# A change to a kernel

A Trainium2 kernel in Tile for eight cores. Each change is traced through the code before it is run; then its result is given, and at the end why.

## The kernel

This version passes the check below.

~~~python
import numpy as np
import ml_dtypes
import concourse.bass as bass
from concourse import mybir
F32 = mybir.dt.float32
BF16 = mybir.dt.bfloat16
ALU = mybir.AluOpType
ACTF = mybir.ActivationFunctionType
AX = mybir.AxisListType
G8 = [list(range(8))]
NEG = -100000.0
CAP = 245.0
EPS_LN = 1e-5
EPS_RMS = 1e-6
C_MS, C_TRI, C_VAL = 0, 49, 177
C_N = 178
def input_shard_spec():
    r = ("core_a", "core_b", "hbm")
    return {
        "x": (r, None, None, None),
        "L0_ffn_w13": (r, None, None),
        "L0_ffn_w2": (r, None, None),
        "L0_ffn_norm_w": (r, None),
    }
def _consts():
    c = np.zeros((128, C_N), np.float32)
    valid = np.zeros(128, bool)
    order = np.full(128, -1)
    for b in range(2):
        for t in range(49):
            valid[64 * b + t] = True
            order[64 * b + t] = 49 * b + t
    for b in range(2):
        for a in range(64):
            for k in range(49):
                c[64 * b + a, C_MS + k] = 0.0 if (k <= a or a >= 49) else NEG
    for t1 in range(128):
        for t in range(128):
            if valid[t1] and valid[t] and order[t1] < order[t]:
                c[t1, C_TRI + t] = 1.0
    c[:, C_VAL] = valid
    return c.astype(ml_dtypes.bfloat16)
def _sel():
    c = np.zeros((7, 7, 128), np.float32)
    for jj, j in enumerate([0, 2, 4, 6, 1, 3, 5]):
        for i in range(7):
            for b in range(2):
                c[jj, i, 64 * b + 7 * i + j] = 1.0
    return c.reshape(7, -1).astype(ml_dtypes.bfloat16)
def kernel(tc, ins, outs):
    nc = tc.nc
    out = outs[0]
    cst_d = nc.inline_tensor(_consts(), name="kconsts")
    id_d = nc.inline_tensor(np.eye(128, dtype=np.float32).astype(ml_dtypes.bfloat16), name="kident")
    sel_d = nc.inline_tensor(_sel(), name="ksel")
    rt = np.zeros((8, 8), np.float32)
    for p in range(8):
        rt[p, :p] = 1.0
    rank_d = nc.inline_tensor(rt, name="krank")
    ET = mybir.EngineType
    with tc.tile_pool(name="sb", bufs=1) as sb, tc.tile_pool(
        name="ps", bufs=1, space=bass.MemoryType.PSUM
    ) as ps, tc.manual_schedule(engines={ET.PE, ET.DVE, ET.Activation, ET.SP}):
        def bank(i, shape, dt, name):
            return ps.tile(shape, dt, name=name, tag="b%d" % i)
        X = sb.tile([84, 8, 7, 16], BF16, name="X")
        X2 = sb.tile([84, 7, 8, 16], BF16, name="X2")
        cwn = sb.tile([96, 2, 768], BF16, name="cwn")
        identt = sb.tile([128, 128], BF16, name="identt")
        selt = sb.tile([7, 7, 128], BF16, name="selt")
        cst = sb.tile([128, C_N], BF16, name="cst")
        w13n = sb.tile([128, 8, 192], BF16, name="w13n")
        w2n = sb.tile([96, 2, 512], BF16, name="w2n")
        nwn = sb.tile([1, 192], BF16, name="nwn")
        posn = sb.tile([7, 7, 192], BF16, name="posn")
        cbn = sb.tile([1, 192], BF16, name="cbn")
        wq = [sb.tile([97, 2, 768], BF16, name="wq%d" % i) for i in range(3)]
        wo = sb.tile([128, 6, 192], BF16, name="wo")
        bo = sb.tile([1, 192], BF16, name="bo")
        gwn = sb.tile([8, 192], BF16, name="gwn")
        rankrow = sb.tile([1, 8], F32, name="rankrow")
        def load_w(eng, i, c):
            W = ins["L0_attn_W_" + "QKV"[i]]
            eng.dma_start(
                out=wq[i][0:96, c, :].rearrange("p (h m) -> p h m", h=12),
                in_=W[:, 96 * c:96 * c + 96, :].rearrange("h d m -> d h m"),
            )
        def load_b(eng, i):
            eng.dma_start(
                out=wq[i][96:97, 1, :],
                in_=ins["L0_attn_b_" + "QKV"[i]][:, :].rearrange("(o h) m -> o (h m)", o=1),
            )
        nc.sync.dma_start(
            out=X[:].rearrange("p a b c -> p (a b c)"),
            in_=ins["x"][:, :, :, :].rearrange("b c (i y) w -> (b c i) (y w)", i=14),
        )
        nc.sync.dma_start(out=identt[:], in_=id_d[:, :])
        pv = ins["L0_tok_pos_table"][:, :]
        for jp, (j0, nj) in enumerate(((0, 4), (4, 3))):
            for ip, (i0, ni) in enumerate(((0, 4), (1, 3))):
                src = bass.AP(
                    tensor=pv.tensor,
                    offset=pv.offset + (ip * 4 * 32 + jp * 4) * 192,
                    ap=[[9 * 192, nj], [9 * 32 * 192, ni], [1, 192]],
                )
                (nc.sync, nc.gpsimd)[jp].dma_start(out=posn[j0:j0 + nj, i0:7:2, :], in_=src)
        nc.scalar.dma_start(
            out=cwn[:],
            in_=ins["L0_tok_conv_w"][:, :, :, :].rearrange("(c p) i a b -> p c (i a b)", c=2),
        )
        nc.scalar.dma_start(out=selt[:].rearrange("a b c -> a (b c)"), in_=sel_d[:, :])
        nc.scalar.dma_start(out=cbn[:], in_=ins["L0_tok_conv_b"][:].unsqueeze(0))
        nc.scalar.dma_start(
            out=w13n[:], in_=ins["L0_ffn_w13"][0, :, :].rearrange("(p c) d -> p c d", c=8)
        )
        load_w(nc.scalar, 0, 0)
        load_w(nc.scalar, 0, 1)
        nc.sync.dma_start(out=nwn[:], in_=ins["L0_ffn_norm_w"][:, :])
        load_w(nc.sync, 1, 0)
        load_w(nc.sync, 1, 1)
        load_b(nc.gpsimd, 0)
        load_b(nc.gpsimd, 1)
        nc.gpsimd.dma_start(out=cst[:], in_=cst_d[:, :])
        load_b(nc.gpsimd, 2)
        nc.gpsimd.dma_start(out=gwn[:], in_=ins["L0_ffn_gate_w"][:, :])
        nc.gpsimd.dma_start(out=bo[:], in_=ins["L0_attn_b_O"][:].unsqueeze(0))
        nc.sync.dma_start(
            out=w2n[:], in_=ins["L0_ffn_w2"][0, :, :].rearrange("(c p) h -> p c h", p=96)
        )
        load_w(nc.sync, 2, 0)
        load_w(nc.sync, 2, 1)
        nc.sync.dma_start(
            out=wo[:],
            in_=ins["L0_attn_W_O"][:, :, :].rearrange("(p two) m d -> (two m) p d", two=2),
        )
        pid = nc.sync.partition_id()
        nc.sync.dma_start(out=rankrow[:], in_=rank_d[bass.ds(pid, 1), :])
        nc.scalar.preload_act_table(ACTF.Exp)
        ident = identt[:]
        ones = sb.tile([128, 128], BF16, name="ones")
        onesf = sb.tile([1, 128], F32, name="onesf")
        mhalf = sb.tile([128, 1], F32, name="mhalf")
        phalf = sb.tile([128, 1], F32, name="phalf")
        pT = sb.tile([128, 6, 128], BF16, name="pT")
        xTh = sb.tile([97, 2, 113], BF16, name="xTh")
        xTl = sb.tile([96, 2, 113], BF16, name="xTl")
        identf = sb.tile([128, 128], F32, name="identf")
        identc = identf[:].rearrange("p (b t) -> p b t", b=2)[:, :, 0:49]
        diag = sb.tile([128, 2, 49], F32, name="diag")
        hc = sb.tile([128, 192], F32, name="hc")
        zTf = sb.tile([96, 2, 128], F32, name="zTf")
        zTh = sb.tile([128, 6, 128], BF16, name="zTh")
        zTl = sb.tile([128, 6, 128], BF16, name="zTl")
        Pf = sb.tile([128, 12, 64], F32, name="Pf")
        V = sb.tile([128, 2, 6, 64], F32, name="V")
        act = [sb.tile([128, 4, 128], BF16, name="act%d" % i) for i in range(2)]
        nc.vector.memset(ones[:], 1.0)
        nc.vector.memset(pT[:], 0.0)
        nc.vector.memset(xTh[:], 0.0)
        nc.vector.memset(xTl[:], 0.0)
        nc.vector.memset(xTh[96:97, :, :], 1.0)
        nc.vector.memset(onesf[:], 1.0)
        nc.vector.memset(mhalf[:], -0.5)
        nc.vector.memset(phalf[:], 0.5)
        nc.gpsimd.memset(Pf[:], 0.0)
        nc.gpsimd.memset(zTh[:], 0.0)
        nc.gpsimd.memset(zTl[:], 0.0)
        nc.gpsimd.memset(zTf[:], 0.0)
        for a in act:
            nc.gpsimd.memset(a[:], 0.0)
        ndum = [0]
        def warm(bk, n, cols=512):
            t = bank(bk, [128, 512], F32, "dm%d" % ndum[0])
            ndum[0] += 1
            for _ in range(n):
                nc.tensor.matmul(
                    t[:, 0:cols], ones[:], ones[:, 0:1].to_broadcast([128, cols]),
                    start=True, stop=True,
                    skip_group_check=True,
                )
        warm(7, 7)
        Xv = X[:].rearrange("p y j x -> p j y x")
        nc.vector.tensor_copy(X2[:], Xv)
        nc.vector.tensor_copy(identf[:], ident)
        xp = bank(2, [128, 7, 84], BF16, "xp")
        for j in range(7):
            nc.tensor.transpose(
                xp[:, j, :], X2[:, j, :, :].rearrange("p y x -> p (y x)"), ident[0:84, 0:84]
            )
        wTs = sb.tile([128, 6, 192], BF16, name="wTs")
        ct = [bank(0, [128, 3, 192], BF16, "cwT0"), bank(1, [128, 3, 192], BF16, "cwT1")]
        for kk in range(6):
            for c in range(2):
                nc.tensor.transpose(
                    ct[kk // 3][:, kk % 3, 96 * c:96 * c + 96],
                    cwn[:, c, 128 * kk:128 * kk + 128],
                    ident[0:96, 0:96],
                )
        for hf in range(2):
            for b in range(2):
                src = xp[:].rearrange("p j (b c i h) -> p b h c i j", b=2, c=3, h=2)[:, b, hf]
                dst = pT[:].rearrange("p (c h) t -> p c h t", h=2)[:, :, hf, 64 * b:64 * b + 49]
                dst = dst.rearrange("p c (i j) -> p c i j", j=7)
                if b == 0:
                    nc.vector.tensor_copy(dst, src)
                else:
                    nc.scalar.copy(dst, src)
        nc.vector.tensor_copy(wTs[:, 0:3, :], ct[0][:])
        nc.scalar.copy(wTs[:, 3:6, :], ct[1][:])
        nws = sb.tile([96, 2], F32, name="nws")
        mine13 = sb.tile([96, 2, 1024], BF16, name="mine13")
        mine2 = sb.tile([128, 4, 192], BF16, name="mine2")
        every13 = sb.tile([96, 8, 2, 1024], BF16, name="every13")
        every2 = sb.tile([128, 8, 4, 192], BF16, name="every2")
        nwp = bank(7, [96, 2], F32, "nwp")
        for c in range(2):
            nc.tensor.matmul(
                nwp[:, c:c + 1], nwn[0:1, 96 * c:96 * c + 96], ones[0:1, 0:1], start=True, stop=True
            )
        w13T = [bank(5 + c, [96, 8, 128], BF16, "w13T%d" % c) for c in range(2)]
        def tr13(c):
            for k in range(8):
                nc.tensor.transpose(w13T[c][:, k, :], w13n[:, k, 96 * c:96 * c + 96], ident)
        def evac13(c):
            src = w13T[c][:].rearrange("p k (g q) -> p g k q", g=2)
            dst = mine13[:, c, :].rearrange("p (g k q) -> p g k q", g=2, k=8)
            return dst, src
        nc.vector.tensor_copy(nws[:], nwp[:])
        warm(7, 2)
        tr13(0)
        tr13(1)
        hp = bank(3, [128, 192], F32, "hp")
        nc.tensor.matmul(hp[:], ones[0:1, :], cbn[:], start=True, stop=False)
        for i in range(7):
            nc.tensor.matmul(hp[:], selt[:, i, :], posn[:, i, :], start=False, stop=False)
        for k in range(6):
            nc.tensor.matmul(hp[:], pT[:, k, :], wTs[:, k, :], start=False, stop=(k == 5))
        for c in range(2):
            d13, s13 = evac13(c)
            nc.scalar.mul(d13, s13, nws[:, c:c + 1])
        h = sb.tile([128, 192], F32, name="h")
        st = sb.tile([128, 6], F32, name="st")
        mv = sb.tile([128, 2], F32, name="mv")
        rstd = sb.tile([128, 1], F32, name="rstd")
        nc.vector.bn_stats(st[:], hp[:])
        nc.vector.bn_aggr(mv[:], st[:])
        nc.vector.tensor_scalar_add(rstd[:], mv[:, 1:2], EPS_LN)
        nc.gpsimd.tensor_tensor(rstd[:], rstd[:], mhalf[:], ALU.pow)
        nc.vector.tensor_scalar(hc[:], hp[:], mv[:, 0:1], None, ALU.subtract)
        nc.vector.tensor_scalar(diag[:], identc, rstd[:], None, ALU.mult)
        nc.scalar.copy(h[:], hp[:])
        warm(4, 3)
        t2 = bank(0, [128, 4, 192], BF16, "w2T")
        for k in range(4):
            for c2 in range(2):
                for c in range(2):
                    nc.tensor.transpose(
                        t2[64 * c2:64 * c2 + 64, k, 96 * c:96 * c + 96],
                        w2n[:, c, 2 * k + c2:512:8], ident[0:96, 0:96],
                    )
        warm(4, 3)
        xTp = bank(7, [96, 2, 98], F32, "xTp")
        for c in range(2):
            nc.tensor.matmul(
                xTp[:, c, :], hc[:, 96 * c:96 * c + 96],
                diag[:].rearrange("p b t -> p (b t)"), start=True, stop=True,
            )
        warm(4, 1)
        nc.scalar.copy(xTh[0:96, :, 0:98], xTp[:])
        nc.scalar.copy(mine2[:], t2[:])
        nc.vector.tensor_tensor(xTl[:, :, 0:98], xTp[:], xTh[0:96, :, 0:98], ALU.subtract)
        xparts = ((xTh, 0, 96), (xTh, 1, 97), (xTl, 0, 96), (xTl, 1, 96))
        qT = sb.tile([128, 6, 98], F32, name="qT")
        kT = sb.tile([128, 6, 98], F32, name="kT")
        for which, dst, banks in ((0, qT, (1, 5)), (1, kT, (2, 4))):
            ts = [bank(banks[half], [128, 3, 98], F32, "qk%d%d" % (which, half)) for half in range(2)]
            for g in range(2):
                for half in range(2):
                    for p3 in range(3):
                        p = 3 * half + p3
                        for i in (2 * g, 2 * g + 1):
                            xs, c, K = xparts[i]
                            nc.tensor.matmul(
                                ts[half][:, p3, :], wq[which][0:K, c, 128 * p:128 * p + 128],
                                xs[0:K, c, 0:98],
                                start=(i == 0 and p3 == 0), stop=(i == 3), skip_group_check=True,
                            )
            d0, d1 = dst[:, 0:3, :], dst[:, 3:6, :]
            if which == 0:
                nc.vector.tensor_scalar_mul(d0, ts[0][:], 0.125)
                nc.scalar.mul(d1, ts[1][:], 0.125)
            else:
                nc.vector.tensor_copy(d0, ts[0][:])
                nc.scalar.copy(d1, ts[1][:])
        maskS = cst[:, C_MS:C_MS + 49].unsqueeze(1).to_broadcast([128, 6, 49])
        negm = sb.tile([128, 2, 6], BF16, name="negm")
        ssum = sb.tile([128, 6, 2], F32, name="ssum")
        rsum = sb.tile([128, 12], F32, name="rsum")
        sc = [bank(3, [128, 6, 49], F32, "sc0"), bank(7, [128, 6, 49], F32, "sc1")]
        for r in range(2):
            nc.tensor.matmul(sc[r][:], ident, maskS, start=True, stop=False, skip_group_check=True)
        warm(6, 1)
        for p in range(6):
            for r in range(2):
                for b in range(2):
                    nc.tensor.matmul(
                        sc[r][64 * b:64 * b + 49, p, :],
                        qT[64 * r:64 * r + 64, p, 49 * b:49 * b + 49],
                        kT[64 * r:64 * r + 64, p, 49 * b:49 * b + 49],
                        start=False, stop=True, skip_group_check=True,
                    )
        for r in range(2):
            nc.vector.tensor_reduce(negm[:, r, :], sc[r][:], axis=AX.X, op=ALU.max, negate=True)
        vb = [bank(b, [128, 6, 64], F32, "v%d" % b) for b in range(2)]
        wv = [wq[2][:, c, :].rearrange("k (p r m) -> k p r m", p=6, r=2) for c in range(2)]
        def vmm(b, i):
            xs, c, K = xparts[i]
            for r in range(2):
                nc.tensor.matmul(
                    vb[b][64 * r:64 * r + 64, :, :], xs[0:K, c, 49 * b:49 * b + 64],
                    wv[c][0:K, :, r, :], start=(i == 0), stop=(i == 3), skip_group_check=True,
                )
        Pv = Pf[:].rearrange("q (p r) k -> q p r k", r=2)
        def fold(r):
            nc.tensor.matmul(
                sc[r][:], ident, negm[:, r, :].unsqueeze(2).to_broadcast([128, 6, 49]),
                start=False, stop=True, skip_group_check=True,
            )
        vmm(0, 0)
        vmm(0, 1)
        fold(0)
        nc.scalar.activation(Pv[:, :, 0, 0:49], sc[0][:], ACTF.Exp)
        vmm(0, 2)
        fold(1)
        nc.scalar.activation(Pv[:, :, 1, 0:49], sc[1][:], ACTF.Exp)
        vmm(0, 3)
        nc.scalar.copy(V[:, 0], vb[0][:])
        for i in range(4):
            vmm(1, i)
        nc.scalar.copy(V[:, 1], vb[1][:])
        nc.vector.tensor_reduce(ssum[:, :, 0], Pv[:, :, 0, 0:49], axis=AX.X, op=ALU.add)
        nc.vector.tensor_reduce(ssum[:, :, 1], Pv[:, :, 1, 0:49], axis=AX.X, op=ALU.add)
        nc.vector.reciprocal(rsum[:], ssum[:].rearrange("q p r -> q (p r)"))
        PTp = [bank(2, [128, 3, 128], F32, "PTp0"), bank(4, [128, 3, 128], F32, "PTp1")]
        PT = sb.tile([128, 6, 2, 49], F32, name="PT")
        for j in range(3):
            nc.vector.tensor_tensor(
                Pf[:, 4 * j:4 * j + 4, 0:49], Pf[:, 4 * j:4 * j + 4, 0:49],
                rsum[:, 4 * j:4 * j + 4].unsqueeze(2).to_broadcast([128, 4, 49]), ALU.mult,
            )
            for p in (2 * j, 2 * j + 1):
                nc.tensor.transpose(
                    PTp[p // 3][:, p % 3, :],
                    Pf[:, 2 * p:2 * p + 2, :].rearrange("q a k -> q (a k)"), identf[:],
                )
        for hf, cp in ((0, nc.scalar.copy), (1, nc.vector.tensor_copy)):
            cp(
                PT[:, 3 * hf:3 * hf + 3],
                PTp[hf][:].rearrange("k p (b t) -> k p b t", b=2)[:, :, :, 0:49],
            )
        gwp = bank(3, [96, 2, 8], BF16, "gwp")
        gwT = sb.tile([96, 2, 8], F32, name="gwT")
        for c in range(2):
            nc.tensor.transpose(gwp[:, c, :], gwn[:, 96 * c:96 * c + 96], ident[0:8, 0:8])
        warm(6, 1)
        with tc.collective(
            replica_groups=G8, shared_outs=[every13[:], every2[:]], sems=2, stream="w"
        ) as cc:
            cc.remote_dma_broadcast_einops(
                every13[:].rearrange("p r c h -> p r (c h)"),
                mine13[:].rearrange("p c h -> p (c h)"),
                remote_sem=cc.sems[0], repeat="R p f -> S p R f",
            )
            cc.remote_dma_broadcast_einops(
                every2[:].rearrange("p r c h -> p r (c h)"),
                mine2[:].rearrange("p c h -> p (c h)"),
                remote_sem=cc.sems[1], repeat="R p f -> S p R f",
            )
            cc.wait_inc(cc.sems[0], 16, acquire=[every13[:]])
            cc.wait_inc(cc.sems[1], 16, acquire=[every2[:]])
        zp = [bank((6, 5)[hf], [128, 3, 2, 49], F32, "zp%d" % hf) for hf in range(2)]
        def zmm(r, p, b, first):
            nc.tensor.matmul(
                zp[p // 3][64 * r:64 * r + 64, p % 3, b, :],
                V[64 * r:64 * r + 49, b, p, :], PT[64 * r:64 * r + 49, p, b, :],
                start=first, stop=True, skip_group_check=True,
            )
        for step in range(2):
            for p3 in range(3):
                for b in range(2):
                    for r in range(2):
                        zmm(r, 3 * (r ^ step) + p3, b, p3 == 0 and b == 0)
            if step == 0:
                at = bank(0, [128, 192], F32, "at")
                nc.tensor.matmul(
                    at[:, 0:64], ones[:], ones[:, 0:64], start=True, stop=False,
                    skip_group_check=True,
                )
        nc.tensor.matmul(
            at[:], ones[0:1, :], bo[:], start=True, stop=False, skip_group_check=True
        )
        nc.tensor.matmul(
            at[:], identf[:], h[:], start=False, stop=False, skip_group_check=True
        )
        nc.vector.tensor_copy(gwT[:], gwp[:])
        for hf in range(2):
            zh = zTh[:, 3 * hf:3 * hf + 3, :].rearrange("m p (b t) -> m p b t", b=2)[:, :, :, 0:49]
            zl = zTl[:, 3 * hf:3 * hf + 3, :].rearrange("m p (b t) -> m p b t", b=2)[:, :, :, 0:49]
            nc.scalar.copy(zh, zp[hf][:])
            nc.vector.tensor_tensor(zl, zp[hf][:], zh, ALU.subtract)
        for hf, zz in ((0, zTh), (1, zTh), (0, zTl), (1, zTl)):
            for p in range(3 * hf, 3 * hf + 3):
                nc.tensor.matmul(
                    at[:], zz[:, p, :], wo[:, p, :], start=False,
                    stop=(zz is zTl and p == 5), skip_group_check=True,
                )
        nc.scalar.preload_act_table(ACTF.Silu)
        warm(2, 7)
        h2 = sb.tile([128, 192], F32, name="h2")
        st2 = sb.tile([128, 6], F32, name="st2")
        mv2 = sb.tile([128, 2], F32, name="mv2")
        va = sb.tile([128, 1], F32, name="va")
        s2 = sb.tile([128, 1], F32, name="s2")
        ve2 = sb.tile([128, 1], F32, name="ve2")
        rve = sb.tile([128, 1], F32, name="rve")
        q2 = sb.tile([128, 1], F32, name="q2")
        invr = sb.tile([128, 1], F32, name="invr")
        zTb = sb.tile([96, 2, 98], BF16, name="zTb")
        nc.vector.bn_stats(st2[:], at[:])
        nc.vector.bn_aggr(mv2[:], st2[:])
        nc.vector.tensor_scalar(
            va[:], mv2[:, 1:2], 1.0 + EPS_RMS / 4, EPS_RMS / 4 * EPS_LN, ALU.mult, ALU.add
        )
        nc.gpsimd.tensor_tensor(s2[:], va[:], mhalf[:], ALU.pow)
        hc2 = sb.tile([128, 192], F32, name="hc2")
        diag2 = sb.tile([128, 2, 49], F32, name="diag2")
        nc.vector.tensor_scalar(hc2[:], at[:], mv2[:, 0:1], None, ALU.subtract)
        nc.vector.tensor_scalar(diag2[:], identc, s2[:], None, ALU.mult)
        nc.scalar.copy(h2[:], at[:])
        nc.vector.tensor_scalar_add(ve2[:], mv2[:, 1:2], EPS_LN)
        nc.vector.reciprocal(rve[:], ve2[:])
        nc.vector.tensor_mul(q2[:], va[:], rve[:])
        nc.gpsimd.tensor_tensor(invr[:], q2[:], phalf[:], ALU.pow)
        z2p = bank(1, [96, 2, 98], F32, "z2p")
        for c in range(2):
            nc.tensor.matmul(
                z2p[:, c, :], hc2[:, 96 * c:96 * c + 96],
                diag2[:].rearrange("p b t -> p (b t)"), start=True, stop=True,
            )
        warm(2, 1)
        nc.vector.tensor_copy(zTb[:], z2p[:])
        nc.scalar.copy(
            zTf[:].rearrange("p c (b t) -> p c b t", b=2)[:, :, :, 0:49],
            z2p[:].rearrange("p c (b t) -> p c b t", b=2),
        )
        lg = bank(7, [128, 8], F32, "lg")
        l = sb.tile([128, 8], F32, name="l")
        mx = sb.tile([128, 8], F32, name="mx")
        sel = sb.tile([128, 8], BF16, name="sel")
        cnt = sb.tile([1, 8], F32, name="cnt")
        cnts = sb.tile([1, 8, 8], F32, name="cnts")
        nb = sb.tile([128, 1], F32, name="nb")
        th = sb.tile([128, 8], F32, name="th")
        wgt = sb.tile([128, 8], F32, name="wgt")
        oc = sb.tile([1, 8, 8], F32, name="oc")
        offs = sb.tile([1, 8], F32, name="offs")
        cw = sb.tile([128, 8], F32, name="cw")
        cs = sb.tile([128, 1], F32, name="cs")
        cz = sb.tile([128, 1], F32, name="cz")
        acc = sb.tile([128, 192], F32, name="acc")
        fin = sb.tile([128, 192], BF16, name="fin")
        sgs = [sb.tile([128, 4, 98], BF16, name="sg%d" % i) for i in range(2)]
        g, u, y = {}, {}, {}
        def gmm(e):
            g[e] = bank((2, 3)[e % 2], [128, 4, 98], F32, "g%d" % e)
            gu(e, g[e], 0)
        def umm(e):
            u[e] = bank((4, 5)[e % 2], [128, 4, 98], F32, "u%d" % e)
            gu(e, u[e], 512)
        def gu(e, dst, h0):
            for k in range(4):
                for c in range(2):
                    nc.tensor.matmul(
                        dst[:, k, :], every13[:, e, c, h0 + 128 * k:h0 + 128 * k + 128],
                        zTb[:, c, :], start=(c == 0), stop=(c == 1),
                    )
        def ymm(e):
            y[e] = bank((6, 0, 1)[e % 3], [128, 192], F32, "y%d" % e)
            for k in range(4):
                nc.tensor.matmul(
                    y[e][:], act[e % 2][:, k, :], every2[:, e, k, :], start=(k == 0), stop=(k == 3)
                )
        def silu(e):
            nc.scalar.activation(sgs[e % 2][:], g[e][:], ACTF.Silu)
        def mul(e):
            nc.vector.tensor_mul(
                act[e % 2][:].rearrange("p k (b t) -> p k b t", b=2)[:, :, :, 0:49],
                sgs[e % 2][:].rearrange("p k (b t) -> p k b t", b=2),
                u[e][:].rearrange("p k (b t) -> p k b t", b=2),
            )
        def comb(e):
            nc.vector.scalar_tensor_tensor(
                (fin if e == 7 else acc)[:], y[e][:], cw[:, e:e + 1], acc[:], ALU.mult, ALU.add
            )
        gmm(0)
        for c in range(2):
            nc.tensor.matmul(lg[:], zTf[:, c, :], gwT[:, c, :], start=(c == 0), stop=(c == 1))
        silu(0)
        umm(0)
        nc.vector.max(mx[:], lg[:])
        nc.vector.tensor_scalar(sel[:], lg[:], mx[:, 1:2], None, ALU.is_ge)
        cntp = bank(6, [1, 8], F32, "cntp")
        nc.tensor.matmul(cntp[:], cst[:, C_VAL:C_VAL + 1], sel[:], start=True, stop=True)
        nc.vector.tensor_copy(cnt[:], cntp[:])
        with tc.collective(replica_groups=G8, shared_outs=[cnts[:]], sems=1, stream="c") as cc:
            cc.remote_dma_broadcast_einops(
                cnts[:], cnt[:], remote_sem=cc.sems[0], repeat="R p f -> S p R f"
            )
            cc.wait_inc(cc.sems[0], 16, acquire=[cnts[:]])
        mul(0)
        gmm(1)
        silu(1)
        umm(1)
        nc.vector.tensor_scalar_mul(l[:], lg[:], invr[:])
        nc.vector.tensor_scalar(nb[:], mx[:, 0:1], mx[:, 1:2], -0.5, ALU.add, ALU.mult)
        nc.vector.tensor_mul(nb[:], nb[:], invr[:])
        nc.scalar.activation(th[:], l[:], ACTF.Tanh, bias=nb[:])
        ymm(0)
        mul(1)
        gmm(2)
        silu(2)
        umm(2)
        nc.vector.tensor_scalar(wgt[:], th[:], 0.5, 0.5, ALU.mult, ALU.add)
        nc.vector.tensor_mul(wgt[:], wgt[:], sel[:])
        ymm(1)
        mul(2)
        nc.vector.tensor_mul(oc[:], cnts[:], rankrow[:].unsqueeze(2).to_broadcast([1, 8, 8]))
        nc.vector.tensor_reduce(
            offs[:], oc[:].rearrange("p r e -> p e r"), axis=AX.X, op=ALU.add
        )
        gmm(3)
        silu(3)
        umm(3)
        posp = bank(7, [128, 8], F32, "posp")
        nc.tensor.matmul(posp[:], cst[:, C_TRI:C_TRI + 128], sel[:], start=True, stop=False)
        nc.tensor.matmul(posp[:], onesf[:], offs[:], start=False, stop=True)
        ymm(2)
        mul(3)
        nc.vector.scalar_tensor_tensor(
            cw[:], posp[:], CAP - 0.5, wgt[:], ALU.is_lt, ALU.mult
        )
        nc.vector.reduce_sum(cs[:], cw[:], axis=AX.X)
        nc.vector.scalar_tensor_tensor(cz[:], cs[:], invr[:], s2[:], ALU.mult, ALU.mult)
        nc.vector.scalar_tensor_tensor(acc[:], hc2[:], cz[:], h2[:], ALU.mult, ALU.add)
        comb(0)
        gmm(4)
        silu(4)
        umm(4)
        ymm(3)
        mul(4)
        comb(1)
        comb(2)
        for e in range(5, 8):
            gmm(e)
            silu(e)
            umm(e)
            ymm(e - 1)
            mul(e)
            comb(e - 2)
        ymm(7)
        comb(6)
        comb(7)
        fall = sb.tile([128, 8, 192], BF16, name="fall")
        with tc.collective(replica_groups=G8, shared_outs=[fall[:]], sems=1, stream="f") as cc:
            cc.remote_dma_broadcast_einops(
                fall[:], fin[:], remote_sem=cc.sems[0], repeat="R p f -> S p R f"
            )
            cc.wait_inc(cc.sems[0], 16, acquire=[fall[:]])
        ov = out[:, :, :].rearrange("(r b) t d -> b t r d", b=2)
        nc.sync.dma_start(out=ov[0], in_=fall[0:49, :, :])
        nc.scalar.dma_start(out=ov[1], in_=fall[64:113, :, :])
~~~

## The check

Each version is built for the chip and then run in the instruction-level simulator with its race detector on. The run must end, and the outputs must be finite and agree with the reference within bounds. A version can fail by a data race, a semaphore race, a deadlock, NaN or inf, wrong values, a read of memory that it has not written, or a refusal by the build. The simulator fills memory that was never written with NaN and refuses most reads of bytes that still belong to an earlier tile. Tile gives a tile its slot at its first write; tiles of one tag take their slots in the order in which the code first writes them, while other ready work may be reordered; a deadlock over slots is found when the kernel is built. The race detector takes semaphore waits and drains, with what follows from them, as order. Queue order serves between TensorE's matmuls and transposes, except in the row-tile case below; on another engine it does not order a compute instruction's write after an earlier compute instruction's read, whatever the distance. It also counts as data races, when nothing orders them, two engines on one PSUM bank and 32-partition quadrant, reads included; two matmuls from different row tiles of one tiling mode into one bank and quadrant; and two Pool instructions in which different Q7 cores both read or both write the same 16 partitions, the cores being counted from each operand's start partition. A wait on an engine's compute instruction covers its earlier compute instructions. Most reads of SBUF or PSUM bytes last written under another tensor's name are refused, padding included.

## Change 1, to the kernel above

~~~diff
--- before.py
+++ after.py
@@ -108,14 +108,15 @@
             out=cwn[:],
             in_=ins["L0_tok_conv_w"][:, :, :, :].rearrange("(c p) i a b -> p c (i a b)", c=2),
         )
+        nc.scalar.preload_act_table(ACTF.Exp)
         nc.scalar.dma_start(out=selt[:].rearrange("a b c -> a (b c)"), in_=sel_d[:, :])
         nc.scalar.dma_start(out=cbn[:], in_=ins["L0_tok_conv_b"][:].unsqueeze(0))
-        nc.scalar.dma_start(
+        nc.sync.dma_start(out=nwn[:], in_=ins["L0_ffn_norm_w"][:, :])
+        nc.sync.dma_start(
             out=w13n[:], in_=ins["L0_ffn_w13"][0, :, :].rearrange("(p c) d -> p c d", c=8)
         )
-        load_w(nc.scalar, 0, 0)
-        load_w(nc.scalar, 0, 1)
-        nc.sync.dma_start(out=nwn[:], in_=ins["L0_ffn_norm_w"][:, :])
+        load_w(nc.sync, 0, 0)
+        load_w(nc.sync, 0, 1)
         load_w(nc.sync, 1, 0)
         load_w(nc.sync, 1, 1)
         load_b(nc.gpsimd, 0)
@@ -135,13 +136,12 @@
         )
         pid = nc.sync.partition_id()
         nc.sync.dma_start(out=rankrow[:], in_=rank_d[bass.ds(pid, 1), :])
-        nc.scalar.preload_act_table(ACTF.Exp)
         ident = identt[:]
         ones = sb.tile([128, 128], BF16, name="ones")
         onesf = sb.tile([1, 128], F32, name="onesf")
         mhalf = sb.tile([128, 1], F32, name="mhalf")
         phalf = sb.tile([128, 1], F32, name="phalf")
-        pT = sb.tile([128, 6, 128], BF16, name="pT")
+        pT = [sb.tile([128, 3, 128], BF16, name="pT%d" % i) for i in range(2)]
         xTh = sb.tile([97, 2, 113], BF16, name="xTh")
         xTl = sb.tile([96, 2, 113], BF16, name="xTl")
         identf = sb.tile([128, 128], F32, name="identf")
@@ -155,7 +155,8 @@
         V = sb.tile([128, 2, 6, 64], F32, name="V")
         act = [sb.tile([128, 4, 128], BF16, name="act%d" % i) for i in range(2)]
         nc.vector.memset(ones[:], 1.0)
-        nc.vector.memset(pT[:], 0.0)
+        for t in pT:
+            nc.vector.memset(t[:], 0.0)
         nc.vector.memset(xTh[:], 0.0)
         nc.vector.memset(xTl[:], 0.0)
         nc.vector.memset(xTh[96:97, :, :], 1.0)
@@ -196,15 +197,11 @@
                     cwn[:, c, 128 * kk:128 * kk + 128],
                     ident[0:96, 0:96],
                 )
-        for hf in range(2):
+        for hf, cp in ((0, nc.vector.tensor_copy), (1, nc.scalar.copy)):
             for b in range(2):
                 src = xp[:].rearrange("p j (b c i h) -> p b h c i j", b=2, c=3, h=2)[:, b, hf]
-                dst = pT[:].rearrange("p (c h) t -> p c h t", h=2)[:, :, hf, 64 * b:64 * b + 49]
-                dst = dst.rearrange("p c (i j) -> p c i j", j=7)
-                if b == 0:
-                    nc.vector.tensor_copy(dst, src)
-                else:
-                    nc.scalar.copy(dst, src)
+                dst = pT[hf][:, :, 64 * b:64 * b + 49].rearrange("p c (i j) -> p c i j", j=7)
+                cp(dst, src)
         nc.vector.tensor_copy(wTs[:, 0:3, :], ct[0][:])
         nc.scalar.copy(wTs[:, 3:6, :], ct[1][:])
         nws = sb.tile([96, 2], F32, name="nws")
@@ -234,7 +231,9 @@
         for i in range(7):
             nc.tensor.matmul(hp[:], selt[:, i, :], posn[:, i, :], start=False, stop=False)
         for k in range(6):
-            nc.tensor.matmul(hp[:], pT[:, k, :], wTs[:, k, :], start=False, stop=(k == 5))
+            nc.tensor.matmul(
+                hp[:], pT[k % 2][:, k // 2, :], wTs[:, k, :], start=False, stop=(k == 5)
+            )
         for c in range(2):
             d13, s13 = evac13(c)
             nc.scalar.mul(d13, s13, nws[:, c:c + 1])
@@ -250,14 +249,6 @@
         nc.vector.tensor_scalar(diag[:], identc, rstd[:], None, ALU.mult)
         nc.scalar.copy(h[:], hp[:])
         warm(4, 3)
-        t2 = bank(0, [128, 4, 192], BF16, "w2T")
-        for k in range(4):
-            for c2 in range(2):
-                for c in range(2):
-                    nc.tensor.transpose(
-                        t2[64 * c2:64 * c2 + 64, k, 96 * c:96 * c + 96],
-                        w2n[:, c, 2 * k + c2:512:8], ident[0:96, 0:96],
-                    )
         warm(4, 3)
         xTp = bank(7, [96, 2, 98], F32, "xTp")
         for c in range(2):
@@ -267,12 +258,11 @@
             )
         warm(4, 1)
         nc.scalar.copy(xTh[0:96, :, 0:98], xTp[:])
-        nc.scalar.copy(mine2[:], t2[:])
         nc.vector.tensor_tensor(xTl[:, :, 0:98], xTp[:], xTh[0:96, :, 0:98], ALU.subtract)
         xparts = ((xTh, 0, 96), (xTh, 1, 97), (xTl, 0, 96), (xTl, 1, 96))
         qT = sb.tile([128, 6, 98], F32, name="qT")
         kT = sb.tile([128, 6, 98], F32, name="kT")
-        for which, dst, banks in ((0, qT, (1, 5)), (1, kT, (2, 4))):
+        for which, dst, banks in ((0, qT, (0, 1)), (1, kT, (2, 4))):
             ts = [bank(banks[half], [128, 3, 98], F32, "qk%d%d" % (which, half)) for half in range(2)]
             for g in range(2):
                 for half in range(2):
@@ -338,6 +328,14 @@
         for i in range(4):
             vmm(1, i)
         nc.scalar.copy(V[:, 1], vb[1][:])
+        t2 = bank(5, [128, 4, 192], BF16, "w2T")
+        for k in range(4):
+            for c2 in range(2):
+                for c in range(2):
+                    nc.tensor.transpose(
+                        t2[64 * c2:64 * c2 + 64, k, 96 * c:96 * c + 96],
+                        w2n[:, c, 2 * k + c2:512:8], ident[0:96, 0:96],
+                    )
         nc.vector.tensor_reduce(ssum[:, :, 0], Pv[:, :, 0, 0:49], axis=AX.X, op=ALU.add)
         nc.vector.tensor_reduce(ssum[:, :, 1], Pv[:, :, 1, 0:49], axis=AX.X, op=ALU.add)
         nc.vector.reciprocal(rsum[:], ssum[:].rearrange("q p r -> q (p r)"))
@@ -363,6 +361,7 @@
         for c in range(2):
             nc.tensor.transpose(gwp[:, c, :], gwn[:, 96 * c:96 * c + 96], ident[0:8, 0:8])
         warm(6, 1)
+        nc.scalar.copy(mine2[:], t2[:])
         with tc.collective(
             replica_groups=G8, shared_outs=[every13[:], every2[:]], sems=2, stream="w"
         ) as cc:
~~~

### Trace

1. The diff, in order.
   - `preload_act_table(ACTF.Exp)` moves up to just behind the `cwn` load on the scalar queue.
   - The loads of `w13n` and `wq[0]` move from scalar to sync, and the line of `nwn` moves up above them.
   - `pT` [128,6,128] becomes two tiles `pT0`, `pT1` of [128,3,128], each with a DVE memset.
   - The copies out of `xp` (bank 2) are dealt by `hf` instead of by `b`: DVE takes hf 0, ACT takes hf 1.
   - The `hp` matmuls read `pT[k % 2][:, k // 2, :]`.
   - The `w2T` transposes and the copy to `mine2` leave their early places.
   - The q banks go from (1, 5) to (0, 1).
   - `w2T` becomes bank 5, written after `vmm(1, i)`; `mine2` is copied just before the "w" collective.

2. Moved loads. Does any consumer rely on the old queue? `w13n` is read by `tr13`, `wq[0]` by the q matmuls, `nwn` by the `nwp` matmuls. Each is an ordinary tile with one DMA write per region, issued before its reader in the code. Tile derives the wait from the tile access, not from the issuing queue. The Trainium skill's DMA page says the same queue is not a substitute for waiting on the completion semaphore; no two of these loads overlap in bytes (`wq[0][0:96, c, :]` for c = 0, 1, and row 96 of c = 1 from `load_b`). Sync and scalar are both hardware-descriptor queues, and none of these loads casts BF16 inputs in a way the old queue allowed and the new one does not. Closed.

3. Preload. Exp is requested earlier on ACT, and no other preload stands between it and the Exp activations until Silu, which keeps its place. It touches no tile that the diff changes. Closed.

4. Index map of `pT`. The old view was `"p (c h) t -> p c h t"` with h=2, so k = 2c + h. New: h = k % 2, c = k // 2.
   - k=0: pT0 slot 0.
   - k=3: pT1 slot 1, old (c=1, h=1).
   - k=5: pT1 slot 2, old (c=2, h=1).
   The pairing with `wTs[:, k, :]` stays the same.

5. Shapes of the copy. `src` for b, hf is [128, c=3, i=7, j=7] from 84 = 2·3·7·2. `dst` is `pT[hf][:, :, 64b:64b+49]`, [128,3,49], split to [128,3,7,7]. For b=1 the columns are 64 to 112, inside 128. Columns 49–63 and 113–127 hold the memset zeros, and `for t in pT` covers both tiles, so each `hp` matmul reads 128 written columns. The ACT copies into `pT1` follow a DVE memset of the same tile: a write after write that Tile tracks, so ACT waits on it. BF16 into SBUF from PSUM is a legal write on both engines.

6. Could DVE and ACT meet on bank 2? DVE now runs (hf0,b0), (hf0,b1) and ACT runs (hf1,b0), (hf1,b1), all reading `xp` on all quadrants. The Trainium skill's PSUM page counts read against read as a collision. All four read one tile, and Tile serializes any same-bank pair of two engines within a tensor, so ACT's first copy waits on DVE's second. In program order DVE comes first and depends on nothing of ACT's here, so there is no cycle. The same rule governs `ct[0]` and `ct[1]`, which are in separate banks and have one reader each.

7. Bank 0 sequence: `cwT0`, `qk00`, `v0`, `at`, then y1, y4, y7. `cwT0` is released by the DVE copy to `wTs[:, 0:3]`, well before the q matmuls in the code. `qk00` is released by `nc.vector.tensor_scalar_mul(d0, ...)`, which stands before `vmm(0, 0)`. `v0` is released by `nc.scalar.copy(V[:, 0], ...)`, before the first write of `at`. Every release stands above the next tile's first write, and on the in-order engines nothing above it waits for something below.

8. Bank 1 sequence: `cwT1`, `qk01`, `v1`, `z2p`, y2, y5. `cwT1` is released by the ACT copy to `wTs[:, 3:6]`; `qk01` by `nc.scalar.mul(d1, ...)`, ahead of `vmm(1, i)` in the code; `v1` by the copy to `V[:, 1]`. No slot cycle.

9. Bank 5 sequence: `w13T0`, `w2T`, `zp1`, u1, u3 and so on. `w13T0` is released by `nc.scalar.mul(d13, s13, ...)` for c=0, long before. `w2T` is 4·192·2 = 1536 B, under 2048 B. Its only reader is `nc.scalar.copy(mine2[:], t2[:])`, above the first `zmm` with p//3 = 1. That `zmm` waits on an ACT copy which waits only on the transposes, issued by PE before the `PTp` transposes. ACT on the way there does the V copies and `PT` half 0; the latter needs PE's `Pf` transposes, which need DVE. None needs `zp1`. Closed.

10. Written bits. For q, `start=(i == 0 and p3 == 0)` per half clears all four quadrants of that half's bank; p3 = 1, 2 then find clear bits and overwrite. For which=0 half=1 this is now bank 1, with no other open group there: `cwT1` is done, and half 0 is in bank 0. `zp1` after `w2T`: the first matmul for r=0 and the first for r=1 each carry start on their own 64 partitions, so whatever bits bank 5 held are cleared for both quadrant pairs.

11. Complete writes of `w2T`. k in 0..3, c2 in 0..1 gives partitions 0–63 and 64–127, c gives columns 0–95 and 96–191. The slice `2k+c2:512:8` has 64 entries; for k=3, c2=1 it is 7, 15, …, 511. The full `t2[:]` read sees only its own bytes. Each transposed run has 96 BF16 elements, even and starting on a 4-byte boundary (192·2 and 96·2 bytes). Contraction rows begin at 0 for all sixteen transposes, so no two row tiles meet in one quadrant.

12. Neighbours of the moved transposes on PE: before, `vmm(1, i)` in bank 1; after, the `Pf` transposes in banks 2 and 4. ACT and DVE touch `V[:, 1]`, SBUF sums, and no bank 5 in between. No collision is open.

13. Does the collective see `mine2`? The copy now stands right above the "w" collective, whose send reads `mine2[:]`; that read is traced after the write, so the send waits. `mine13` is unchanged. `every2` is first read in `ymm(0)`, behind `acquire=[every2[:]]`. A later send only delays; the peers run the same program and no core needs the weights before sending its own.

14. Weighing. Values are unchanged: the same products, the same accumulation order in `hp`. The riskiest new access is `w2T` in bank 5 between `w13T0` and `zp1`, closed by `nc.scalar.copy(mine2[:], t2[:])` standing above the `zmm` loop. Next is the shared reading of `xp`, closed by same-bank serialization. No fault remains, so the forecast is a pass.

Verdict before the run: it passes the check (chance of passing: 92 in 100).

### Result

The version passed the check.

## Why change 1 passed

A near version read memory that it had not written, or went out of bounds:

~~~text
concourse.bass_interp.WorkerFailure: Worker process crashed during simulation: 1 (exit code 1), 2 (exit code 1), 3 (exit code 1), 5 (exit code 1), 7 (exit code 1)
Worker 1 raised RuntimeError: Attempt to read data for sbuf tensor mine2_223 (id: 45) accessed memory that's uninitialized
(The other workers' errors are in this exception's `raised`, and on stderr.)
~~~

From that version to this one:

~~~diff
--- before.py
+++ after.py
@@ -362,4 +362,5 @@
             nc.tensor.transpose(gwp[:, c, :], gwn[:, 96 * c:96 * c + 96], ident[0:8, 0:8])
         warm(6, 1)
+        nc.scalar.copy(mine2[:], t2[:])
         with tc.collective(
             replica_groups=G8, shared_outs=[every13[:], every2[:]], sems=2, stream="w"
@@ -377,5 +378,4 @@
             cc.wait_inc(cc.sems[0], 16, acquire=[every13[:]])
             cc.wait_inc(cc.sems[1], 16, acquire=[every2[:]])
-        nc.scalar.copy(mine2[:], t2[:])
         zp = [bank((6, 5)[hf], [128, 3, 2, 49], F32, "zp%d" % hf) for hf in range(2)]
         def zmm(r, p, b, first):
~~~

The place easiest to break was the source of the "w" collective. The change drops `nc.scalar.copy(mine2[:], t2[:])` from behind the `xTh` copy, and with it the early `w2T` transposes, so `mine2` needs a new write ahead of the broadcast that reads `mine2[:]`. The line stands after `warm(6, 1)` and directly above `with tc.collective(`. Tile derives dependencies from accesses in the order the code writes them, so the send depends on that copy, and the copy on the bank 5 transposes.

The near version differs in that one line: the same copy stood after both `cc.wait_inc` calls. The send then had no earlier write to wait for, and the message names the tensor, `mine2_223`, as read while uninitialized. The `acquire=[every2[:]]` could not help: `wait_inc` declares an arriving count and guards the acquired buffers, while `mine2` is the local source.

The rule is from the code and the message: a pushed buffer must be written above its push. The other risk, `w2T` in bank 5 before `zp1`, holds because that same copy, its only reader, precedes the `zmm` loop.

The trace in hindsight. Step 13 decided it: the copy "stands right above the "w" collective", so the send's read is traced after the write; the near version's run confirms that this position matters. Steps 9 and 11 correctly settle bank 5 and the full writing of `w2T`. Step 2's remark about casting rests on the input dtypes, which are not printed, but both queues are hardware-descriptor queues, so moving between them alters nothing there. The pass settles the shared reading of `xp` in step 6, in the simulator, and the slot order of banks 0, 1 and 5, when the kernel is built.

To carry over. When a change moves the copy that fills a collective's source buffer, check that it still stands above the send in the code; `acquire=` on the destination does not protect the source.
